# A change to a kernel

A Trainium2 kernel in raw Bass. Each change is traced through the code before it is run; then its result is given, and at the end why.

## The inputs

From the reference program:

~~~python
kernel_name = 'mk_decoder_preln_d2_seqx_r8_778fd9'
~~~

The reference program's inputs, by name, type and shape:

~~~text
x: float32 [128, 64, 128]
ctx_1024: float32 [128, 64, 128]
mask_Bx1xS2_bk0: bool [128, 1, 64]
L0_attn_wq: float32 [128, 128]
L0_attn_bq: float32 [128]
L0_attn_wk: float32 [64, 128]
L0_attn_bk: float32 [64]
L0_attn_wv: float32 [64, 128]
L0_attn_bv: float32 [64]
L0_attn_wo: float32 [128, 128]
L0_attn_bo: float32 [128]
L0_attn_ln_g: float32 [128]
L0_attn_ln_b: float32 [128]
L0_xattn_Wq: float32 [128, 128]
L0_xattn_bq: float32 [128]
L0_xattn_Wk: float32 [128, 128]
L0_xattn_bk: float32 [128]
L0_xattn_Wv: float32 [128, 128]
L0_xattn_bv: float32 [128]
L0_xattn_We: float32 [128, 256]
L0_xattn_be: float32 [128]
L0_ffn_gamma: float32 [128]
L0_ffn_beta: float32 [128]
L0_ffn_w_q: float32 [2048, 128]
L0_ffn_keys: float32 [8, 32, 2, 128]
L0_ffn_key_in: float32 [1024, 128]
L0_ffn_key_out: float32 [1024, 128]
L1_attn_q_w: float32 [128, 128]
L1_attn_q_b: float32 [128]
L1_attn_k_w: float32 [128, 128]
L1_attn_k_b: float32 [128]
L1_attn_v_w: float32 [128, 128]
L1_attn_v_b: float32 [128]
L1_attn_o_w: float32 [128, 128]
L1_attn_o_b: float32 [128]
L1_xattn_W_out: float32 [128, 128]
L1_xattn_scale: float32 []
L1_xattn_log_C: float32 []
L1_ffn_router_w: float32 [128, 8]
L1_ffn_up_w: float32 [8, 128, 512]
L1_ffn_down_w: float32 [8, 512, 128]
~~~

## The kernel

This version passes the check below. Parts that the changes do not touch are left out, as marked.

~~~python
from contextlib import ExitStack
import numpy as np
import concourse.bass as bass
from concourse import mybir
P = 128
SEQ = 64
HEADS = 16
DH = P // HEADS
PAIRS = HEADS // 2
SETS = 2
PER_SET = HEADS // SETS
PARTS = 3
# ... lines 13 to 16 left out
NKEY = 32
BLOCK = 32
PH = 8
TOPK = 8
NEXP = NKEY * NKEY
CHUNKS = NEXP // P
# ... lines 23 to 47 left out
        self.t, self.u, self.pair = t, u, pair
    def now(self, base=0):
        return self.t + (base + 1)
    def before(self, n, base=0):
        return self.t + (base + 1 - n)
# ... lines 53 to 58 left out
def need(eng, sem, value):
    if isinstance(value, int) and value <= 0:
        return
    eng.wait_ge(sem, value)
def tile_col(block, T):
    return block.rearrange("p (t o) -> p t o", o=1)[:, T.t, :]
def staggered(nc, eng, tiles, segments, unrolled=0):
    lag = max(l for l, _ in segments)
    peel = max(lag + 2 + lag % 2, unrolled)
    for s in range(peel):
        for l, seg in segments:
            if s >= l:
                seg(Tile(s - l, (s - l) % 2, (s - l) // 2))
    with nc.Fori(peel // 2, tiles // 2, engines=[eng.engine]) as i:
        for u in range(2):
            for l, seg in segments:
                seg(Tile(2 * i + (u - l), (u - l) % 2, i + (u - l) // 2))
    for s in range(tiles, tiles + lag):
        for l, seg in segments:
            if s - l < tiles:
                seg(Tile(s - l, (s - l) % 2, (s - l) // 2))
def build(nc, x, ctxT, ctx, mask, consts, rows, cols, wq0, wk0, wv0, wo0, xWq, xWk, xWvT, xWeT, wqk, keysT, key_inT,
          key_out, wq1, wk1, wv1, wo1, wout, scal, router, up, down, out):
    NT = x.shape[0] // P
    NG = NT // GROUP
    with ExitStack() as es:
        def sb(name, shape, dt=F32):
            return es.enter_context(nc.sbuf_tensor(name, shape, dt))
        def sem(name):
            return es.enter_context(nc.semaphore(name))
# ... lines 89 to 99 left out
        Mk = sb("Mk", [P, 2 * PH * NKEY])
# ... lines 101 to 128 left out
        ident = C("ident")
        WORK = 19200
        work_space = ExitStack()
        w8 = work_space.enter_context(nc.sbuf_tensor("w8", [P, 2 * NEXP], F32))
# ... lines 133 to 139 left out
        kin = w8[:, 0:NEXP]
        kout = w8[:, 1024:2048].rearrange("p (c d) -> p c d", c=CHUNKS)
        top = [0]
        def carve(n):
            a = top[0]
            top[0] += n
            assert top[0] <= WORK, top[0]
            return work[:, a:a + n]
# ... lines 148 to 170 left out
        rqk = carve(2 * PH * P).rearrange("p (n d) -> p n d", n=2 * PH)
        rkey = carve(2 * PH * NKEY).rearrange("p (n d) -> p n d", n=2 * PH)
# ... lines 173 to 192 left out
        NS = PH * NKEY
        BEST = 2 * PH * TOPK
# ... lines 195 to 198 left out
        DIFF = carve(2 * (BEST + 2 * NS)).rearrange("p (u n) -> p u n", u=2)
        EX = carve(2 * (BEST + 5 * NS)).rearrange("p (u n) -> p u n", u=2)
        V8 = carve(2 * BEST).rearrange("p (u n k) -> p u n k", u=2, k=TOPK)
        CD = carve(PH * PAIRED).rearrange("p (h n) -> p h n", h=PH)
        T8 = carve(2 * PH * TOPK).rearrange("p (u h k) -> p u h k", u=2, k=TOPK)
# ... lines 204 to 218 stand in the diff
        def keys_diff(u):
            return DIFF[:, u, BEST:].rearrange("p (s h k) -> p s h k", s=2, h=PH)
        def keys_of(u):
            return EX[:, u, BEST:BEST + 2 * NS].rearrange("p (s h k) -> p s h k", s=2, h=PH)
        def best_of(u):
            return EX[:, u, 0:BEST].rearrange("p (s h k) -> p s h k", s=2, h=PH)
        def terms_of(u):
            return EX[:, u, BEST + NS:BEST + 5 * NS].rearrange("p (n h k) -> p n h k", n=4, h=PH)
        WIDE_Y, REST, DEEP_X = 1, 2, 3
        FAR = 2.0 ** 100
        NEXT_BELOW = 1.0 - 2.0 ** -24
        chosen_terms = XY[:, 2:6].rearrange("p n h k -> p (n h) k")
# ... lines 231 to 237 stand in the diff
        RING = 2
        SLOTS = 4
        STEPS = 2 * MOE
        AHEAD = 4
# ... lines 242 to 260 left out
        h_up = sb("h_up", [P, RING, 2, WIDE], F32R)
        w_low, d_low = sb("w_low", [P, MOE, HID], F32R), sb("d_low", [P, MOE, HC, P], F32R)
        h_low = sb("h_low", [P, RING, 2, WIDE], F32R)
        assert RING * 2 * WIDE == after_aTg
        sb("routing_work", [P, lg_end - after_aTg])
        a_up, a_low = sb("a_up", [P, 2, WIDE], F32R), sb("a_low", [P, 2, WIDE], F32R)
        gT = sb("gates_turned", [P, 2, WIDE])
        prod, acc, GB = sb("weighted", [P, WIDE]), sb("summed", [P, 2, WIDE]), sb("gates_spread", [P, SLOTS, WIDE])
        assert lg_end + (7 + SLOTS) * WIDE >= attn_end
        w_up, d_up = sb("w_up", [P, MOE, HID], F32R), sb("d_up", [P, MOE, HC, P], F32R)
        assert lg_end + 4 * WIDE + 2 * MOE * HID + (5 + SLOTS) * WIDE <= WORK
        gate_rows = nc.dram_tensor("gate_rows", [NT // QUAD, MOE, WIDE], F32).ap()
        ps = es.enter_context(nc.psum_tensor("ps", [P, 8, 512], F32))
        def bank(b, a, n=P):
            return ps[:, b, a:a + n]
        psS = ps[:, 0:2, :].rearrange("p b (n k) -> p (b n) k", k=SEQ)
        psPT = ps[:, 2:4, :]
        psST = ps[:, 0:2, :]
# ... lines 279 to 285 left out
        psOh = ps[:, 7, 0:PAIRS * 2 * (DH + 1)].rearrange("p (i b d) -> p i b d", i=PAIRS, b=2)
        def group_bank(b, n=P):
            return ps[:, b, 0:GROUP * n].rearrange("p (t d) -> p t d", t=GROUP)
        psE, psVT, psSx, psVx, psAx, psXT, psXO = (group_bank(0), group_bank(1), group_bank(2, SEQ), group_bank(3), group_bank(4),
                                                   group_bank(5), group_bank(6))
        psAg, psYg = [group_bank(4), group_bank(5)], [group_bank(6), group_bank(7)]
        psRg = [group_bank(6, MOE), group_bank(7, MOE)]
        psBN = group_bank(7)
        psTurn, psRoute = group_bank(6), group_bank(6, MOE)
# ... lines 295 to 301 stand in the diff
        psD = [bank(4 + n, 0, WIDE) for n in range(2)]
        gates_of = t64[:, 0:8, :].rearrange("p n t -> p (n t)")[:, 0:2 * QUAD * MOE].rearrange("p (u t n) -> p u t n", u=2, t=QUAD)
        psGT = ps[0:MOE, 7, 0:WIDE]
        psB = bank(7, 0, WIDE).rearrange("p (t d) -> p t d", t=QUAD)
        cTv = cT[:, :].rearrange("p (t b q) -> p t b q", b=2, q=SEQ)
        cTt = cT[:, :].rearrange("p (t d) -> p t d", d=P)
        xTt = xT_all.rearrange("p (t d) -> p t d", d=P)
        cT_quad = cT[:, :].rearrange("p (t d) -> p t d", d=WIDE)
        xs_quad = xs[:, :, :].rearrange("p (s t) d -> p s t d", t=QUAD)
        xs_g, o_g, xT_g, cT_g = by_group(xs), by_group(o_all), by_group(xTt), by_group(cTt)
# ... lines 312 to 322 left out
        phase = sem("phase_ready")
# ... lines 324 to 347 left out
        cand_ready, cand_seen, far_ready, rest_ready, terms_ready = (
            sem("candidates_ready"), sem("candidates_seen"), sem("far_ready"), sem("rest_ready"), sem("terms_ready"))
        rank_seen, keys_turned = sem("rank_seen"), sem("keys_turned")
        less_second, in2_ready, top_ready, hot_ready = (
            sem("less_second"), sem("in_top2_ready"), sem("top_ready"), sem("one_hot_ready"))
# ... lines 353 to 360 stand in the diff
        up_done, hid_ready, h_up_ready, h_split, down_done = (
            sem("up_done"), sem("hidden_ready"), sem("hidden_up_ready"), sem("hidden_split"), sem("down_done"))
        gb_in = [sem(f"gates_spread{n}_in") for n in range(SLOTS)]
        prod_ready, acc_done, back_done, out_ready = sem("prod_ready"), sem("acc_done"), sem("back_done"), sem("out_ready")
        PHASE = dict(attn0=1, norm0=2, out0=3, cross0=4, memory=5, attn1=6, cross1=7, routing=8, experts=9)
# ... lines 366 to 374 left out
        def _(sp):
# ... lines 376 to 390 left out
            for n in range(X_PARTS):
                part = slice(n * NT // X_PARTS, (n + 1) * NT // X_PARTS)
                sp.dma_start(xs[:, part, :], xv[:, part, :]).then_inc(x_in[n], 16)
            for dst, src in loads:
                sp.dma_start(dst, src).then_inc(loaded, 16)
            sp.dma_start(cT[:, :], ctxT).then_inc(ctx_loaded, 16)
            sp.wait_ge(phase, PHASE["norm0"])
            sp.dma_start(kin, key_inT).then_inc(tables, 16)
# ... lines 399 to 404 stand in the diff
            sp.wait_ge(phase, PHASE["cross1"])
            ctx_v, ctxT_v = ctx.rearrange("(t p) d -> t p d", p=P), ctxT.rearrange("p (t c) -> t p c", c=P)
            def ctx_load(T):
                need(sp, vb_ready, T.before(2, ATTN["cross1"]))
                sp.dma_start(ctile[:, T.u, :], ctx_v[T.t]).then_inc(ctx_in[T.u], 16)
            def keys_load(T):
                need(sp, sT_done, T.before(2))
                sp.dma_start(ctx_keys[:, T.u, :], ctxT_v[T.t]).then_inc(keys_in[T.u], 16)
            staggered(nc, sp, NT, [(0, ctx_load), (0, keys_load)])
            ov = out.rearrange("(t p) d -> p t d", p=P)
            def keep_gate_rows(T):
                sp.wait_ge(gT_ready, T.now())
                sp.dma_start(gate_rows[T.t], gT[0:MOE, T.u, :]).then_inc(rows_out, 16)
            def spread_gates(T):
                sp.wait_ge(rows_out, T.step(16, 16))
                for e in range(MOE):
                    need(sp, prod_ready, T.step(MOE, e + 1 - SLOTS))
                    sp.dma_start(GB[:, e % SLOTS, :], gate_rows[T.t, e].unsqueeze(0).to_broadcast([P, WIDE])).then_inc(gb_in[e % SLOTS], 16)
            def store(T):
                sp.wait_ge(out_ready, T.now())
                sp.dma_start(ov.rearrange("p (s t) d -> p s t d", t=QUAD)[:, T.t], xs_quad[:, T.t]).then_inc(stored, 16)
            staggered(nc, sp, NT // QUAD, [(0, keep_gate_rows), (0, spread_gates), (2, store)])
            sp.wait_ge(stored, 16 * (NT // QUAD))
        @block.gpsimd
        def _(pool):
# ... lines 430 to 437 left out
            pool.tensor_tensor(part_rows, ident[:, 0:PARTS], ident[:, SEQ:SEQ + PARTS], ALU.add)
            pool.tensor_copy(bias_parts[:, 0], R("bv0")).then_inc(bias_step, 1)
            pool.wait_ge(bias_step, 1)
            pool.tensor_tensor(bias_rest[:, 0], R("bv0"), bias_parts[:, 0], ALU.subtract).then_inc(bias_step, 1)
# ... lines 442 to 444 left out
            pool.tensor_tensor(bias_rest[:, 1], bias_rest[:, 0], bias_parts[:, 1], ALU.subtract).then_inc(bias_step, 1)
# ... lines 446 to 451 left out
            pool.tensor_tensor(bias_rest[:, 0], bias_rest[:, 0], bias_rest[:, 2], ALU.add).then_inc(bias_step, 1)
            pool.wait_ge(bias_step, 6)
            pool.tensor_tensor(bias_b[:, :], bias_b[:, :], bias_rest[:, 0], ALU.add).then_inc(bias_ready, 1)
# ... lines 455 to 464 left out
            def add_output_bias(T):
                pool.wait_ge(xn_ready, T.now(NORM["attn0"]))
                pool.tensor_tensor(xs[:, T.t, :], xs[:, T.t, :], R("bo0"), ALU.add).then_inc(x_biased, 1)
            pool.wait_ge(phase, PHASE["attn0"])
            staggered(nc, pool, NT, [(0, spread(ATTN["attn0"])), (0, add_output_bias)])
# ... lines 470 to 472 left out
            def moments(T):
# ... lines 474 to 481 left out
                pool.tensor_tensor(total, st[:, :, 1], st[:, :, 4], ALU.add)
                pool.tensor_tensor(apart, st[:, :, 1], st[:, :, 4], ALU.subtract)
                pool.tensor_tensor(square, st[:, :, 2], st[:, :, 5], ALU.add).then_inc(moment_step, 1)
# ... lines 485 to 487 left out
                pool.tensor_scalar(square, square, 1.0 / P, EPS, ALU.mult, ALU.add).then_inc(moment_step, 1)
# ... lines 489 to 491 left out
                pool.tensor_tensor(square, square, apart, ALU.add).then_inc(moment_step, 1)
# ... lines 493 to 499 left out
            staggered(nc, pool, NG, [(0, moments)])
            pool.wait_ge(phase, PHASE["memory"])
            def candidates(T):
# ... lines 503 to 506 left out
                pool.tensor_tensor(CD[:, :, 0:TOP2 * TOPK].rearrange("p h (i j) -> p h i j", i=TOP2),
                                   x[:, :, 0:TOP2].unsqueeze(3).to_broadcast([P, PH, TOP2, TOPK]),
                                   y.unsqueeze(2).to_broadcast([P, PH, TOP2, TOPK]), ALU.mult)
                pool.tensor_tensor(CD[:, :, TOP2 * TOPK:].rearrange("p h (i j) -> p h i j", i=DEEP),
                                   x[:, :, TOP2:].unsqueeze(3).to_broadcast([P, PH, DEEP, TOP2]),
                                   y[:, :, 0:TOP2].unsqueeze(2).to_broadcast([P, PH, DEEP, TOP2]), ALU.mult).then_inc(cand_ready, 1)
            def terms(T):
                u = T.u
# ... lines 515 to 530 stand in the diff
                pool.tensor_tensor(deep, rest, second[:, 1], ALU.mult).then_inc(terms_ready, 1)
# ... lines 532 to 539 stand in the diff
            def ctx_values(T):
                u = T.u
                pool.wait_ge(ctx_in[u], T.pair * 16 + 16)
                need(pool, pv_done, T.before(2, ATTN["cross1"]))
                need(pool, w_split, T.before(LATER + 1))
# ... lines 545 to 557 left out
            def lower_weights(T):
# ... lines 559 to 562 left out
                pool.tensor_tensor(w_low_parts[:, T.t], up_parts[:, T.t], w_up_parts[:, T.t], ALU.subtract)
                pool.tensor_tensor(d_low_parts[:, T.t], down_parts[:, T.t], d_up_parts[:, T.t], ALU.subtract).then_inc(w_split, 1)
            staggered(nc, pool, NT, [(0, ctx_values), (LATER, lower_weights)])
        @block.scalar
        def _(act):
            act.wait_ge(loaded, 16 * N_LOADS)
            act.activation(sc[:, 2:3], sc[:, 1:2], ACT.Exp).then_inc(bound_ready, 1)
            act.activation(maskq_b[:, :], C("mask_q"), ACT.Copy)
            act.activation(maskk_b[:, :, :].rearrange("p g c -> p (g c)"), C("mask_k"), ACT.Copy).then_inc(masks_ready, 1)
            act.wait_ge(folds_done, 1)
            act.activation(small[:, A1, :], bank(0, 0), ACT.Copy)
            act.activation(small[:, A2, :], bank(0, P), ACT.Copy)
            act.activation(sc[:, 30:31], bank(5, 0, 1), ACT.Copy)
            act.activation(Mk[:, :], ps[:, 1, :], ACT.Copy).then_inc(folds_ready, 1)
# ... lines 577 to 579 left out
            def copy_aT(base, projected, projected_base):
                def seg(T):
                    act.wait_ge(aT_raw, T.now(base))
                    need(act, projected, T.before(2, projected_base))
                    act.activation(aT[:, T.u, :], psA, ACT.Copy).then_inc(aT_ready, 1)
# ... lines 585 to 590 left out
            def copy_probsT(base, half):
                def seg(T):
# ... lines 593 to 595 left out
                    act.activation(PT[:, T.u, half * 512:half * 512 + 512], psPT[:, half, :], ACT.Copy).then_inc(turned_ready, 1)
# ... lines 597 to 611 left out
            def copy_v(base):
                def seg(T):
                    act.wait_ge(v_done, T.now(base))
                    need(act, pv_done, T.before(2, base))
                    for h in range(2):
                        part = slice(SEQ * h, SEQ * h + SEQ)
                        ins = act.activation(VBp[part, T.u, :, :, h, 0:DH], psV[part, :].rearrange("p (b i d) -> p b i d", b=2, i=PAIRS), ACT.Copy)
# ... lines 619 to 628 left out
            def copy_oT(base):
                def seg(T):
                    act.wait_ge(oT_done, T.now(base))
                    need(act, y_done, T.before(2, PROJ["cross1"]))
                    act.activation(OT[:, T.u, :], psOT, ACT.Copy).then_inc(oT_ready, 1)
# ... lines 634 to 636 left out
            act.wait_ge(phase, PHASE["attn0"])
            b0 = ATTN["attn0"]
            staggered(nc, act, NT, [(6, copy_probsT(b0, 1)), (5, exps(b0)), (2, copy_aT(NORM["attn0"], v_done, b0)), (0, scaled_rows),
# ... lines 640 to 647 left out
            staggered(nc, act, NG, [(0, squares)])
# ... lines 649 to 653 left out
            staggered(nc, act, NG, [(1, copy_ints)])
            deviations(5)
            act.wait_ge(phase, PHASE["cross0"])
            def copy_xnT(T):
                act.wait_ge(aT_raw, T.now(NORM["cross0"]))
                need(act, e_done, T.before(2))
                act.activation(aTg[:, T.u], psAx, ACT.Copy).then_inc(aT_ready, 1)
# ... lines 661 to 668 left out
            def x_exps(T):
# ... lines 670 to 672 left out
                act.activation(Vt[:, u], psVx, ACT.Copy).then_inc(v_ready, 1)
# ... lines 674 to 680 left out
            def copy_pT(T):
                act.wait_ge(pT_raw, T.now())
                need(act, xo_done, T.before(2))
                act.activation(PBT[:, T.u], psXT, ACT.Copy).then_inc(pT_ready, 1)
# ... lines 685 to 691 left out
            def keep_xT(T):
                act.wait_ge(bn_raw, T.now())
                act.activation(xT_g[:, T.t], psBN, ACT.Copy).then_inc(bn_ready, 1)
            staggered(nc, act, NG, [(1, copy_xnT), (3, copy_pT), (2, x_exps), (1, entangle), (6, keep_xT), (5, normed_rows)])
# ... lines 696 to 698 left out
            act.activation(KI.rearrange("p (j i) -> p i j", j=NKEY), kin.rearrange("p (i j) -> p i j", j=NKEY), ACT.Copy).then_inc(keys_turned, 1)
            deviations(6, 1)
            act.wait_ge(phase, PHASE["memory"])
            def normed(T):
                need(act, sim_done, T.before(2))
                act.activation(xb[:, T.u, :], xTt[:, T.t, :], ACT.Identity, scale=sc[:, 13:14], bias=sc[:, 14:15])\
                    .then_inc(xb_ready, 1)
            def key_exps(T):
# ... lines 707 to 709 left out
                act.activation(EX[:, T.u, 0:BEST + 2 * NS], DIFF[:, T.u], ACT.Exp).then_inc(ex_ready, 1)
            def exps_before_gelu(T):
                if T.u == 1:
                    key_exps(T)
            def exps_after_gelu(T):
                if T.u == 0:
                    key_exps(T)
            def best_one_hot(T):
                act.wait_ge(d_ready, T.now())
                need(act, scaled_ready, T.before(2))
                act.activation(hots[:, :, T.u], keys_diff(T.u), ACT.Relu, scale=FAR, bias=1.0).then_inc(top_ready, 1)
            def scaled_one_hots(T):
                u = T.u
                act.wait_ge(hot_ready, T.now())
                act.wait_ge(rz_ready, T.now())
                need(act, sides_ready, T.before(1))
                for h in range(PH):
                    ins = act.activation(one_hot_sides[:, :, :, h, :], one_hots_of(u)[:, :, :, h, :], ACT.Copy, scale=RZ[:, u, h:h + 1])
                ins.then_inc(scaled_ready, 1)
            def above_floor(T):
                u = T.u
                act.wait_ge(floor_ready, T.now())
                act.wait_ge(terms_ready, T.now())
                need(act, xy_ready, T.before(1))
                for h in range(PH):
# ... lines 735 to 744 stand in the diff
            b1 = ATTN["attn1"]
            staggered(nc, act, NT, [(3, copy_probsT(b1, 1)), (0, copy_aT(NORM["attn1"], v_done, b1)), (5, turned_output), (2, exps(b1)),
                                    (0, copy_k("attn1")), (0, copy_q("attn1")), (1, copy_v(b1)), (2, copy_probsT(b1, 0))])
            deviations(8)
            act.wait_ge(experts_in, 32)
            for e in range(0, MOE, 2):
                act.activation(w_up[:, e:e + 2].rearrange("p e h -> p (e h)"), up_w[:, e:e + 2].rearrange("p e h -> p (e h)"), ACT.Copy)
            for e in range(0, MOE, 2):
                ins = act.activation(d_up[:, e:e + 2].rearrange("p e c d -> p (e c d)"),
                                     down_w[:, e:e + 2].rearrange("p e c d -> p (e c d)"), ACT.Copy)
            ins.then_inc(w_step, 1)
            act.wait_ge(phase, PHASE["cross1"])
# ... lines 757 to 765 left out
            staggered(nc, act, NT, [(2, tanhs), (4, copy_oT(OUTT["cross1"])), (2, bounded_exps)])
            deviations(9)
            act.wait_ge(phase, PHASE["routing"])
            def keep_aT(g, bank):
                act.wait_ge(aT_raw, NORM["routing"] + g + 1)
                act.activation(cT_g[:, g], bank, ACT.Copy).then_inc(aT_ready, 1)
# ... lines 772 to 782 left out
            def upper_half(T, k):
# ... lines 784 to 786 left out
                act.activation(h_up[:, n], hid[n], ACT.Copy).then_inc(h_up_ready, 1)
# ... lines 788 to 798 left out
            staggered(nc, act, NT // QUAD, [(0, of(gelu, 0)), (0, of(upper_half, 0)), (0, between)], unrolled=BESIDE + 1)
        @block.tensor
        def _(pe):
# ... lines 802 to 806 left out
            for n in range(2 * PH):
# ... lines 808 to 812 left out
            def transposed(base, banks):
                def seg(T):
                    pe.wait_ge(xn_ready, T.now(base))
                    need(pe, aT_ready, T.before(len(banks), base))
                    for t in range(GROUP):
                        ins = pe.transpose(banks[T.u % len(banks)][:, t, :], xng[:, T.u, t, :], ident)
                    ins.then_inc(aT_raw, 1)
                return seg
            def transposed_beside_q(name, nbase):
                base = ATTN[name]
                def seg(T):
# ... lines 824 to 827 left out
                    pe.transpose(psA, xn[:, T.u, :], ident).then_inc(aT_raw, 1)
# ... lines 829 to 884 left out
            def scoresT(base):
                def seg(T):
                    u = T.u
                    pe.wait_ge(keys_in[u], T.pair * 16 + 16)
# ... lines 889 to 935 left out
            def outputT(base, nbase):
                def seg(T):
                    pe.wait_ge(o_ready, T.now(base))
                    if base == ATTN["cross1"]:
                        need(pe, oT_ready, T.before(1, OUTT["cross1"]))
                        pe.sem_inc(pe_seen, 1)
                        for b in range(2):
                            for h in range(2):
                                side = slice(SEQ * h, SEQ * h + SEQ)
                                ins = pe.matmul(psOT[side, SEQ * b:SEQ * b + SEQ], O[side, T.u, 0, SEQ * b:SEQ * b + SEQ], ident[side, side],
                                                start=True, stop=True)
                    else:
                        need(pe, oT_ready, T.before(1, OUTT["attn1"]))
                        pe.wait_ge(kc_ready, T.ahead(4, base, NT))
                        ins = pe.transpose(psOT1, O[:, T.u, 0], ident)
# ... lines 951 to 963 left out
            pe.wait_ge(phase, PHASE["attn0"])
            pe.wait_ge(bias_ready, 1)
            n0 = NORM["attn0"]
            staggered(nc, pe, NT, [(0, transposed_beside_q("attn0", n0)), (2, project_v("attn0", n0, small[:, WV0, :], bias_b)),
                                   (1, project_q("attn0", n0, wq0_s)), (4, values_of_pairs(b0)), (3, probsT(b0, 0)),
                                   (0, project_k("attn0", n0, wk0_s)), (3, probsT(b0, 1)), (1, scores(b0, False))])
            pe.wait_ge(phase, PHASE["out0"])
# ... lines 971 to 976 left out
            staggered(nc, pe, NG, [(1, transposed(NORM["out0"], psAg)), (2, project_ints)])
            pe.wait_ge(phase, PHASE["cross0"])
# ... lines 979 to 986 left out
            def x_scores(T):
# ... lines 988 to 997 left out
                for t in range(GROUP):
                    ins = pe.transpose(psVx[:, t, :], VT[:, u, t, :], ident)
                ins.then_inc(v_raw, 1)
            def x_probsT(T):
                pe.wait_ge(p_ready, T.now())
                need(pe, pT_ready, T.before(1))
                for t in range(GROUP):
                    ins = pe.transpose(psXT[:, t, :], PB[:, T.u, t, :], ident)
# ... lines 1006 to 1013 left out
            def turn_rows_bn(T):
                pe.wait_ge(bn_xn, T.now())
                need(pe, bn_ready, T.before(1))
                for t in range(GROUP):
                    ins = pe.transpose(psBN[:, t, :], yg[:, T.u, t, :], ident)
                ins.then_inc(bn_raw, 1)
            staggered(nc, pe, NG, [(2, x_scores), (1, transposed(NORM["cross0"], [psAx])), (6, turn_rows_bn), (3, x_probsT), (1, entangled),
                                   (3, x_values)])
            pe.wait_ge(phase, PHASE["memory"])
            pe.wait_ge(tables, 16 * (1 + P // NKEY))
            pe.wait_ge(keys_turned, 1)
            def key_scores(T):
                pe.wait_ge(xb_ready, T.now())
                need(pe, d_ready, T.before(1))
                need(pe, back_ready, T.before(5))
# ... lines 1029 to 1036 stand in the diff
                pe.wait_ge(sides_ready, T.now())
                need(pe, back_ready, T.before(1))
                pe.sem_inc(pe_seen, 1)
                for n in range(BLOCK):
                    for g in range(P // BLOCK):
# ... lines 1042 to 1060 stand in the diff
            staggered(nc, pe, NT, [
                (7, out_project(oT_ready, OUTT["attn1"], PROJ["attn1"], lambda u: OT[:, u, :], small[:, WO1, :], (vb_ready, 4, b1))),
                (4, values_of_pairs(b1)), (2, project_v("attn1", n1, small[:, WV1, :], None)), (3, probsT(b1, 0)), (5, outputT(b1, n1)),
                (0, transposed_beside_q("attn1", n1)), (3, probsT(b1, 1)), (1, scores(b1, True)), (0, project_k("attn1", n1, wk1_s[:, :])),
                (0, project_q("attn1", n1, wq1_s[:, :]))])
            b2 = ATTN["cross1"]
            pe.wait_ge(phase, PHASE["cross1"])
            n2 = NORM["cross1"]
            def place_q(T):
                pe.wait_ge(xn_ready, T.now(n2))
                need(pe, aT_ready, T.before(1, n2))
                pe.transpose(psXQ, xn[:, T.u, :], ident).then_inc(aT_raw, 1)
            staggered(nc, pe, NT, [
                (5, out_project(oT_ready, OUTT["cross1"], PROJ["cross1"], lambda u: OT[:, u, :], small[:, WOUT, :])), (3, values_of_heads(b2)),
                (0, place_q), (1, scoresT(b2)), (3, outputT(b2, n2))])
            pe.wait_ge(phase, PHASE["routing"])
            def turn_rows(g, bank):
                pe.wait_ge(xn_ready, NORM["routing"] + g + 1)
                for t in range(GROUP):
                    ins = pe.transpose(bank[:, t, :], cT_g[:, g, t, :], ident)
# ... lines 1081 to 1117 left out
            def turn_gates(T):
# ... lines 1119 to 1121 left out
                for t in range(QUAD):
                    ins = pe.transpose(psGT[:, t * P:t * P + P], gates_of[:, T.u, t, :], ident)
# ... lines 1124 to 1136 left out
            def back(T):
# ... lines 1138 to 1140 left out
                for t in range(QUAD):
                    ins = pe.transpose(psB[:, t, :], acc[:, T.u, t * P:t * P + P], ident)
# ... lines 1143 to 1162 left out
            staggered(nc, pe, NT // QUAD, [(1, ups(0)), (2, downs(STEPS - 2)), (1, ups(1)), (2, downs(STEPS - 1)), (1, turn_first), (0, turn_later),
                                           (1, between(2, 10)), (2, back), (1, between(10, STEPS))])
        @block.vector
        def _(dve):
            seen = [0]
            def rsqrt(dst, src, width=NT):
                seen[0] += 1
                dve.tensor_scalar(t64[:, 0, 0:width], src, EPS, None, ALU.add).then_inc(var_ready, 1)
# ... lines 1171 to 1276 left out
            dve.sem_inc(phase, 1)
            def quantised_rows(T):
# ... lines 1279 to 1281 left out
                dve.tensor_scalar(xn[:, u, :], xn[:, u, :], MAGIC, -MAGIC, ALU.add, ALU.add).then_inc(xn_step, 1)
# ... lines 1283 to 1314 left out
            def less_maxima(base, g):
                def seg(T):
# ... lines 1317 to 1319 left out
                    dve.tensor_tensor(set_of(PQ, T.u, g), psS[:, heads, :],
                                      mx[:, T.u, heads].unsqueeze(2).to_broadcast([P, PER_SET, SEQ]), ALU.subtract).then_inc(less_max, 1)
# ... lines 1322 to 1342 left out
            def add_output(T):
                dve.wait_ge(y_done, T.now(PROJ["cross1"]))
                dve.tensor_tensor(xs[:, T.t, :], psXY, xs[:, T.t, :], ALU.add).then_inc(y_used, 1)
            def biased_output(T):
                need(dve, res_ready, T.before(2))
                dve.wait_ge(y_done, T.now(PROJ["attn1"]))
                dve.tensor_tensor(ytmp[:, T.u, :], psY, R("bo1"), ALU.add).then_inc(y_used, 1)
            def add_biased(T):
                dve.wait_ge(y_used, T.now(PROJ["attn1"]))
                dve.tensor_tensor(xs[:, T.t, :], xs[:, T.t, :], ytmp[:, T.u, :], ALU.add).then_inc(res_ready, 1)
# ... lines 1353 to 1365 left out
            dve.sem_inc(phase, 1)
# ... lines 1367 to 1388 left out
            dve.sem_inc(phase, 1)
            quant_g, back_g = group_cols(s_in[:, 0, :]), group_cols(s_in[:, 1, :])
            def quantised_output(T):
                u = T.u
                need(dve, aT_raw, T.before(2, NORM["out0"]))
                for t in range(GROUP):
                    ins = dve.tensor_scalar(xng[:, u, t, :], o_g[:, T.t, t, :], quant_g[:, T.t, t:t + 1], MAGIC, ALU.mult, ALU.add)
                ins.then_inc(xn_ready, 1)
            def scaled_projection(T):
                dve.wait_ge(y_done, T.now(PROJ["out0"]))
                for t in range(GROUP):
                    ins = dve.scalar_tensor_tensor(out=xs_g[:, T.t, t, :], in0=psYg[T.u][:, t, :], scalar=back_g[:, T.t, t:t + 1],
                                                   in1=xs_g[:, T.t, t, :], op0=ALU.mult, op1=ALU.add)
# ... lines 1402 to 1408 left out
            staggered(nc, dve, NG, [(0, quantised_output), (2, scaled_projection), (3, stats_of_added)])
# ... lines 1410 to 1413 left out
            dve.sem_inc(phase, 1)
            def x_maxima(T):
# ... lines 1416 to 1420 left out
                dve.tensor_tensor(SX[:, u], psSx, xden[:, 0, u, :].unsqueeze(2).to_broadcast([P, GROUP, SEQ]), ALU.subtract)\
                    .then_inc(nmx_ready, 1)
            def x_sums(T):
                u = T.u
                dve.wait_ge(p_ready, T.now())
                dve.tensor_reduce(xden[:, 1, u, :], PB[:, u], X, ALU.add).then_inc(rden_ready, 1)
                dve.wait_ge(rden_ready, T.now())
                dve.reciprocal(xden[:, 2, u, :], xden[:, 1, u, :]).then_inc(xrec_ready, 1)
            def add_cross(T):
# ... lines 1430 to 1432 left out
                for t in range(GROUP):
                    ins = dve.scalar_tensor_tensor(out=xs_g[:, T.t, t, :], in0=psXO[:, t, :], scalar=xden[:, 2, u, t:t + 1],
                                                   in1=xs_g[:, T.t, t, :], op0=ALU.mult, op1=ALU.add)
# ... lines 1436 to 1444 left out
            staggered(nc, dve, NG, [(2, x_maxima), (7, feature_stats), (3, x_sums), (4, add_cross), (0, normed_groups(NORM["cross0"]))])
# ... lines 1446 to 1453 left out
            dve.tensor_tensor(sc[:, 14:15], K("beta"), sc[:, 29:30], ALU.subtract)
            dve.drain()
            dve.sem_inc(phase, 1)
            sim = psSim.rearrange("p (n k) -> p n k", k=NKEY)
            def top_keys(T):
# ... lines 1459 to 1461 left out
                for n in range(2 * PH):
                    ins = dve.max(V8[:, T.u, n, :], sim[:, n, :])
                ins.then_inc(v8_ready, 1)
            def less_best(T):
# ... lines 1466 to 1469 left out
                dve.tensor_tensor(keys_diff(u), sim.rearrange("p (s h) k -> p s h k", s=2), top.to_broadcast([P, 2, PH, NKEY]),
                                  ALU.subtract).then_inc(d_ready, 1)
            def best_less(T):
# ... lines 1473 to 1476 left out
                dve.tensor_tensor(best_diff(u), best, best[:, :, :, 0:1].to_broadcast([P, 2, PH, TOPK]), ALU.subtract)\
                    .then_inc(best_less_ready, 1)
            def top_pairs(T):
# ... lines 1480 to 1482 left out
                for h in range(PH):
                    ins = dve.max(T8[:, T.u, h, :], CD[:, h, :])
                ins.then_inc(t8_ready, 1)
            def pair_floors(T):
# ... lines 1487 to 1489 left out
            def pair_sums(T):
                need(dve, rz_ready, T.before(2))
                dve.wait_ge(t8_ready, T.now())
                dve.tensor_reduce(Z[:, T.u, :], T8[:, T.u], X, ALU.add).then_inc(z_ready, 1)
            def pair_shares(T):
                need(dve, scaled_ready, T.before(2))
                dve.wait_ge(z_ready, T.now())
                dve.reciprocal(RZ[:, T.u, :], Z[:, T.u, :]).then_inc(rz_ready, 1)
            def chosen(T):
# ... lines 1499 to 1503 left out
            def turn_sides(T):
                dve.wait_ge(xy_ready, T.now())
                dve.wait_ge(scaled_ready, T.now())
                need(dve, spread_done, T.before(2))
                dve.transpose(XT[:, T.u], x_side)
# ... lines 1509 to 1521 stand in the diff
            def stats_with_memory(T):
# ... lines 1523 to 1530 stand in the diff
            bias_columns("bq1", "bk1")
            dve.drain()
            dve.sem_inc(phase, 1)
            b1 = ATTN["attn1"]
            staggered(nc, dve, NT, [(0, normed_beside_spread(NORM["attn1"])), (5, head_sums(b1)), (8, add_biased), (5, normalised(b1, OUTT["attn1"])),
# ... lines 1536 to 1541 left out
            dve.sem_inc(phase, 1)
# ... lines 1543 to 1562 left out
            staggered(nc, dve, NT, [(0, normed_rows(NORM["cross1"])), (1, spread_queries), (5, add_output), (5, stats_of_sum), (3, normalised_heads)])
            row_moments()
            rsqrt(rs[:, :], var)
            dve.sem_inc(phase, 1)
            def normed_in_place(g):
                for t in range(GROUP):
                    ins = dve.tensor_scalar(cT_g[:, g, t, :], xs_g[:, g, t, :], mean_g[:, g, t:t + 1], rs_g[:, g, t:t + 1],
                                            ALU.subtract, ALU.mult)
# ... lines 1571 to 1577 left out
            def less_largest(tiles):
                n = tiles.stop - tiles.start
                dve.drain()
                dve.tensor_tensor(le[:, tiles], lg[:, tiles], l8[:, tiles, 0:1].to_broadcast([P, n, MOE]), ALU.subtract).then_inc(lg_less_max, 1)
                dve.tensor_tensor(lw[:, tiles], lg[:, tiles], l8[:, tiles, MOE_K - 1:MOE_K].to_broadcast([P, n, MOE]), ALU.is_ge)
            def shares(n, tiles):
# ... lines 1584 to 1588 left out
                dve.tensor_reduce(lz[:, 0, tiles], lw[:, tiles], X, ALU.add)
# ... lines 1590 to 1594 left out
            def halves(T):
# ... lines 1596 to 1600 left out
                dve.tensor_tensor(a_low[:, u, :], cT_quad[:, T.t, :], a_up[:, u, :].bitcast(F32), ALU.subtract).then_inc(a_split, 1)
# ... lines 1602 to 1631 left out
            def lower_half(T, k):
# ... lines 1633 to 1635 left out
                dve.tensor_tensor(h_low[:, n], hid[n], h_up[:, n].bitcast(F32), ALU.subtract).then_inc(h_split, 1)
            def added(T, e):
# ... lines 1638 to 1641 left out
                else:
                    dve.tensor_tensor(acc[:, T.u, :], acc[:, T.u, :], prod[:, :], ALU.add).then_inc(acc_done, 1)
# ... lines 1644 to 1661 left out
            def add_experts(T):
                dve.wait_ge(back_done, T.now())
                dve.tensor_tensor(xs_quad[:, T.t], xs_quad[:, T.t], psB, ALU.add).then_inc(out_ready, 1)
# ... lines 1665 to 1740 left out
~~~

## The check

Each version is built for the chip and then run in the instruction-level simulator with its race detector on. The run must end, and the outputs must be finite and agree with the reference within bounds. A version can fail by a data race, a semaphore race, a deadlock, NaN or inf, wrong values, a read of memory that it has not written, or a refusal by the build. The simulator fills memory that was never written with NaN and refuses most reads of bytes that still belong to an earlier tile.

## Change 1, to the kernel above

~~~diff
--- before.py
+++ after.py
@@ -204,15 +204,16 @@
         Z = carve(2 * PH).rearrange("p (u h) -> p u h", u=2)
         FLOOR = carve(2 * PH).rearrange("p (u h) -> p u h", u=2)
         RZ = carve(2 * PH).rearrange("p (u h) -> p u h", u=2)
-        hots = carve(3 * 2 * NS).rearrange("p (r s h k) -> p s r h k", r=3, s=2, h=PH)
-        IN2 = hots[:, :, 2]
+        hots = carve(4 * 2 * NS).rearrange("p (r s h k) -> p s r h k", r=4, s=2, h=PH)
+        IN2 = [hots[:, :, 2 + u] for u in range(2)]
         KI = carve(NEXP)
         sides = carve(8 * NS)
         XY = sides.rearrange("p (k n h) -> p n h k", n=8, h=PH)
         XT = carve(2 * NEXP).rearrange("p (u k t) -> p u k t", u=2, k=NKEY)
         YT = carve(2 * NEXP).rearrange("p (u k t) -> p u k t", u=2, k=NKEY)
         WT = carve(NEXP)
-        HT = carve(2 * NEXP).rearrange("p (u c d) -> p u c d", u=2, c=CHUNKS)
+        HT = carve(2 * NEXP).rearrange("p (u n) -> p u n", u=2)
+        XH = carve(2 * P).rearrange("p (u d) -> p u d", u=2)
         HG = w8[:, 0:NEXP].rearrange("p (c d) -> p c d", c=CHUNKS)
         def best_diff(u):
             return DIFF[:, u, 0:BEST].rearrange("p (s h k) -> p s h k", s=2, h=PH)
@@ -231,7 +232,7 @@
         one_hot_sides = sides.rearrange("p (k a r h) -> p a r h k", a=4, r=2, h=PH)[:, 0:4:3]
         x_side, y_side = [sides.rearrange("p (k a n) -> p k a n", k=NKEY, a=4)[:, :, a:4:2] for a in range(2)]
         def one_hots_of(u):
-            return hots[:, :, u:3:2 - u]
+            return hots[:, :, u:4:2]
         HC = HID // P
         QUAD = 4
         WIDE = QUAD * P
@@ -295,7 +296,7 @@
         psW = ps[:, 0:2, :].rearrange("p q (k t) -> p q k t", k=NKEY)
         psABOVE = ps[:, 2:4, :].rearrange("p q (n h k) -> p (q n) h k", n=2, h=PH)
         psG = ps[:, 4:6, :].rearrange("p b (c d) -> p (b c) d", d=P)
-        psH = ps[:, 6:8, :].rearrange("p b (c d) -> p (b c) d", d=P)
+        psH = ps[:, 6:8, :]
         psM = bank(4, 0)
         psSim = ps[:, 0, :]
         psU = [ps[:, 2 * n:2 * n + 2, :] for n in range(RING)]
@@ -353,8 +354,9 @@
         scaled_ready, best_less_ready = sem("scaled_one_hots_ready"), sem("best_less_ready")
         share_ready, xy_ready, sides_ready, spread_done, back_ready, back_turned = (
             sem("share_ready"), sem("xy_ready"), sem("sides_ready"), sem("spread_done"), sem("back_ready"), sem("back_turned"))
-        h_done, h_ready, hg_ready, m_done = sem("h_done"), sem("h_ready"), sem("hg_ready"), sem("m_done")
+        h_done, h_ready, gated_ready, hg_ready, m_done = sem("h_done"), sem("h_ready"), sem("gated_ready"), sem("hg_ready"), sem("m_done")
         y_used_x, y_used_m = sem("xout_used"), sem("memory_used")
+        raw_in = [sem("raw_tile0_in"), sem("raw_tile1_in")]
         lg_done, lg_ready, lg_less_max, le_ready = sem("lg_done"), sem("lg_ready"), sem("lg_less_max"), sem("le_ready")
         a_step, a_split, w_step, w_split = sem("a_step"), sem("a_split"), sem("w_step"), sem("w_split")
         g_turned, gT_ready, g_ready, rows_out = sem("gates_turned_done"), sem("gates_turned_ready"), sem("gates_taken"), sem("gate_rows_out")
@@ -399,6 +401,11 @@
             for j in range(P // NKEY):
                 sp.dma_start(kout[NKEY * j:NKEY * j + NKEY], key_out.rearrange("(a c j) d -> j a c d", a=NKEY, c=CHUNKS)[j])\
                     .then_inc(tables, 16)
+            sp.wait_ge(phase, PHASE["memory"])
+            def raw_tile(T):
+                need(sp, h_done, T.before(2))
+                sp.dma_start(XH[:, T.u, :], xTt[:, T.t, :]).then_inc(raw_in[T.u], 16)
+            staggered(nc, sp, NT, [(0, raw_tile)])
             sp.wait_ge(phase, PHASE["attn1"])
             sp.dma_start(up_w, up.rearrange("e p h -> p e h")).then_inc(experts_in, 16)
             sp.dma_start(down_w, down.rearrange("e (c p) d -> p e c d", p=P)).then_inc(experts_in, 16)
@@ -515,16 +522,15 @@
                 x, y = keys_of(u)[:, 0], keys_of(u)[:, 1]
                 second = best_of(u)[:, :, :, 1:2].to_broadcast([P, 2, PH, NKEY])
                 rest, deep, wide = [terms_of(u)[:, n] for n in (REST, DEEP_X, WIDE_Y)]
-                need(pool, hot_ready, T.before(1))
-                need(pool, scaled_ready, T.before(1))
-                pool.tensor_tensor(IN2, keys_of(u), second, ALU.subtract).then_inc(less_second, 1)
+                need(pool, scaled_ready, T.before(2))
+                pool.tensor_tensor(IN2[u], keys_of(u), second, ALU.subtract).then_inc(less_second, 1)
                 pool.tensor_tensor(wide, y, second[:, 0], ALU.mult)
                 pool.wait_ge(less_second, T.now())
                 pool.sem_inc(rank_seen, 1)
-                pool.tensor_scalar(IN2, IN2, 0.0, None, ALU.is_ge).then_inc(in2_ready, 1)
+                pool.tensor_scalar(IN2[u], IN2[u], 0.0, None, ALU.is_ge).then_inc(in2_ready, 1)
                 pool.wait_ge(in2_ready, T.now())
                 pool.sem_inc(rank_seen, 1)
-                pool.tensor_scalar(rest, IN2[:, 0], -1.0, 1.0, ALU.mult, ALU.add).then_inc(far_ready, 1)
+                pool.tensor_scalar(rest, IN2[u][:, 0], -1.0, 1.0, ALU.mult, ALU.add).then_inc(far_ready, 1)
                 pool.wait_ge(far_ready, T.now())
                 pool.tensor_tensor(rest, rest, x, ALU.mult).then_inc(rest_ready, 1)
                 pool.wait_ge(rest_ready, T.now())
@@ -532,8 +538,13 @@
             def second_one_hot(T):
                 pool.wait_ge(far_ready, T.now())
                 pool.wait_ge(top_ready, T.now())
-                pool.tensor_tensor(IN2, IN2, hots[:, :, T.u], ALU.subtract).then_inc(hot_ready, 1)
-            staggered(nc, pool, NT, [(0, candidates), (1, second_one_hot), (0, terms)])
+                pool.tensor_tensor(IN2[T.u], IN2[T.u], hots[:, :, T.u], ALU.subtract).then_inc(hot_ready, 1)
+            def gated(T):
+                u = T.u
+                pool.wait_ge(h_ready, T.now())
+                pool.wait_ge(back_ready, T.now())
+                pool.tensor_tensor(HT[:, u], WT, HT[:, u], ALU.mult).then_inc(gated_ready, 1)
+            staggered(nc, pool, NT, [(0, candidates), (1, second_one_hot), (0, terms), (3, gated)])
             pool.wait_ge(phase, PHASE["attn1"])
             staggered(nc, pool, NT, [(0, spread(ATTN["attn1"]))])
             pool.wait_ge(phase, PHASE["cross1"])
@@ -735,10 +746,14 @@
                     ins = act.activation(psABOVE[:, :, h, :], terms_of(u)[:, :, h, :], ACT.Relu, scale=FAR, bias=FLOOR[:, u, h:h + 1])
                 ins.then_inc(share_ready, 1)
             def hidden(T):
-                need(act, hg_ready, T.before(2))
+                need(act, back_turned, T.before(2))
                 act.wait_ge(h_done, T.now())
-                act.activation(HT[:, T.u], psH, ACT.Gelu).then_inc(h_ready, 1)
-            staggered(nc, act, NT, [(0, normed), (2, exps_before_gelu), (5, hidden), (2, exps_after_gelu), (2, best_one_hot), (3, above_floor),
+                act.activation(HT[:, T.u].rearrange("p (b n) -> p b n", b=2), psH, ACT.Gelu).then_inc(h_ready, 1)
+            def copy_gated(T):
+                act.wait_ge(back_turned, T.now())
+                need(act, m_done, T.before(1))
+                act.activation(HG, psG, ACT.Copy).then_inc(hg_ready, 1)
+            staggered(nc, act, NT, [(0, normed), (2, exps_before_gelu), (5, hidden), (2, exps_after_gelu), (2, best_one_hot), (6, copy_gated), (3, above_floor),
                                     (3, scaled_one_hots)])
             deviations(7)
             act.wait_ge(phase, PHASE["attn1"])
@@ -1029,8 +1044,9 @@
                 pe.matmul(psSim, xb[:, T.u, :], Mk[:, :], start=True, stop=True).then_inc(sim_done, 1)
             def hidden(T):
                 need(pe, h_ready, T.before(1))
-                for c in range(CHUNKS):
-                    ins = pe.matmul(psH[:, c, :], KI[:, c * P:c * P + P], xTt[:, T.t, :], start=True, stop=True)
+                pe.wait_ge(raw_in[T.u], T.pair * 16 + 16)
+                for b in range(2):
+                    ins = pe.matmul(psH[:, b, :], XH[:, T.u, :], KI[:, b * WIDE:b * WIDE + WIDE], start=True, stop=True)
                 ins.then_inc(h_done, 1)
             def spread_heads(T):
                 pe.wait_ge(d_ready, T.ahead(4, 0, NT))
@@ -1042,19 +1058,19 @@
                         rows = slice(BLOCK * g, BLOCK * g + BLOCK)
                         ins = pe.matmul(psW[rows, n // 16, :, n % 16], XT[rows, T.u, :, n], YT[rows, T.u, :, n], start=True, stop=True)
                 ins.then_inc(spread_done, 1)
-            def turn_weights(T):
-                pe.wait_ge(back_ready, T.now())
+            def turn_gated(T):
+                pe.wait_ge(gated_ready, T.now())
                 need(pe, hg_ready, T.before(1))
                 need(pe, y_used_m, T.before(1))
                 for c in range(CHUNKS):
-                    ins = pe.transpose(psG[:, c, :], WT[:, c * P:c * P + P], ident)
+                    ins = pe.transpose(psG[:, c, :], HT[:, T.u, c * P:c * P + P], ident)
                 ins.then_inc(back_turned, 1)
             def mixed(T):
                 pe.wait_ge(hg_ready, T.now())
                 for c in range(CHUNKS):
                     ins = pe.matmul(psM, HG[:, c, :], kout[:, c, :], start=c == 0, stop=c == CHUNKS - 1)
                 ins.then_inc(m_done, 1)
-            staggered(nc, pe, NT, [(6, mixed), (0, key_scores), (4, hidden), (5, turn_weights), (4, spread_heads)])
+            staggered(nc, pe, NT, [(7, mixed), (0, key_scores), (6, turn_gated), (4, hidden), (4, spread_heads)])
             b1 = ATTN["attn1"]
             pe.wait_ge(phase, PHASE["attn1"])
             n1 = NORM["attn1"]
@@ -1509,13 +1525,8 @@
                 dve.transpose(YT[:, T.u], y_side).then_inc(sides_ready, 1)
             def turn_back(T):
                 dve.wait_ge(spread_done, T.now())
-                need(dve, back_turned, T.before(1))
+                need(dve, gated_ready, T.before(1))
                 dve.transpose(WT, psW.rearrange("p q k t -> p k q t")).then_inc(back_ready, 1)
-            def gated(T):
-                dve.wait_ge(h_ready, T.now())
-                dve.wait_ge(back_turned, T.now())
-                need(dve, m_done, T.before(1))
-                dve.tensor_tensor(HG, psG, HT[:, T.u], ALU.mult).then_inc(hg_ready, 1)
             def add_memory(T):
                 dve.wait_ge(m_done, T.now())
                 dve.tensor_tensor(xs[:, T.t, :], psM, xs[:, T.t, :], ALU.add).then_inc(y_used_m, 1)
@@ -1523,8 +1534,8 @@
                 dve.wait_ge(y_used_m, T.now())
                 dve.sem_inc(x_seen, 1)
                 dve.bn_stats(st_all[:, T.t, :], xs[:, T.t, :])
-            staggered(nc, dve, NT, [(2, top_pairs), (0, top_keys), (2, pair_floors), (2, pair_sums), (7, stats_with_memory), (0, less_best), (3, chosen), (5, gated),
-                                    (3, turn_sides), (4, turn_back), (5, add_memory), (2, pair_shares), (0, best_less)])
+            staggered(nc, dve, NT, [(2, top_pairs), (0, top_keys), (2, pair_floors), (2, pair_sums), (8, stats_with_memory), (0, less_best), (3, chosen),
+                                    (3, turn_sides), (4, turn_back), (6, add_memory), (2, pair_shares), (0, best_less)])
             row_moments()
             rsqrt(rs[:, :], var)
             blank_values("vones_pairs")
~~~

### Trace

1. The hunks in order:
- `hots` goes from 3 to 4 planes; `IN2` becomes a list of two; `HT` becomes flat `[P,2,1024]`; `XH` `[P,2,128]` is new.
- `one_hots_of` slices `u:4:2`.
- `psH` is banks 6 and 7 as `[P,2,512]`.
- Semaphores `gated_ready` and `raw_in[0..1]` are added.
- SP gains `raw_tile`.
- Pool `terms` and `second_one_hot` use `IN2[u]` with a relaxed wait; Pool gains `gated` at lag 3.
- ACT `hidden` waits on `back_turned`; ACT gains `copy_gated` at lag 6.
- PE `hidden` swaps its operands; `turn_weights` becomes `turn_gated` at lag 6; `mixed` goes to lag 7.
- DVE `turn_back` waits on `gated_ready`; DVE `gated` is gone; `add_memory` is at lag 6 and stats at lag 8.

2. Space. With NS=256 and BEST=128, the visible carves from `DIFF` on are 1280+2816+256+128+48+2048+1024+2048+2048+2048+1024+2048+256, or 17072 floats, plus `CD`. The limit is 19200. Growth is 512+256 floats. `CD` and lines 195 to 198 are not fully given, so the total cannot be closed; the visible part leaves 2128 floats.

3. One-hot planes. `hots[:, :, u:4:2]` gives r=0,2 for u=0 and r=1,3 for u=1. `IN2[u]` is r=2+u. Top plane first, second plane next, as the old slices 0,2 and 1,2 did. The indices match.

4. Reuse of `IN2[u]`. `terms(t)` waits `scaled_ready` for t-2. `scaled_one_hots(t-2)` reads planes u and u+2 and had waited `hot_ready(t-2)`, so both the Pool in-place write and the ACT read are over. For t=0,1 the need is skipped; for t=2 it is 1. `second_one_hot(t-1)` touches the other plane, so dropping its wait exposes nothing.

5. Does the relaxed wait also uncover `terms_of(u)`? Its visible reader is `above_floor(t-2)`, which precedes `scaled_one_hots(t-2)` in ACT's strict FIFO, so `scaled_ready` covers it. The old wait on t-1 additionally implied `sides_ready(t-2)` and thus `xy_ready(t-2)`, which matters if `chosen` reads the terms. The body of `chosen` is left out. `terms_of(u)` plane 0 is the y key half, and `key_exps(t)` rewrites that half in `EX[:, u, 0:BEST+2*NS]`. At ACT step t+2 no printed wait orders this after `chosen(t-2)`, so such a guard would sit in lines 707 to 709. Pool's use of the keys must follow `ex_ready(t)`, which would inherit it. No printed line shows a race, though this place is not fully closed.

6. `XH`. SP waits phase memory, then `need(sp, h_done, T.before(2))`, then loads slot u. PE waits `raw_in[T.u]` for pair*16+16: tile 0 gives 16, tile 2 gives 32, tile 15 gives 128. The DMA for t+2 cannot start until `h_done(t)`, and PE passed its wait before that matmul. So only one DMA per semaphore is in flight, and the full 16 is required, as the Trainium skill's DMA page demands. The source `xT_g` is written by ACT `keep_xT`, before `keys_turned` and `deviations(6, 1)` in ACT's queue; the DVE phase follows that statistics exchange. No memory-phase code shown writes `xTt`.

7. Arithmetic and layout. Before, `psH[:, c]` was KI chunk transposed times x: experts by tokens. Now stationary `XH` is features by tokens and moving KI is 512 columns, giving tokens by experts in one full bank per matmul. `WT` is also tokens by experts, since its chunks used to be transposed before meeting `HT` chunk by chunk. Both use the same c*P+n column numbering. The product transposed into `psG[:, c]` is experts by tokens, what `HG[:, c]` held. Values agree.

8. Operands. Pool `gated` reads `WT` and `HT` and writes `HT`, all SBUF. Core k works on its own partitions. ACT reads `psG`, two fp32 banks, and writes SBUF `HG`. `HG` aliases `kin`, whose last reader is the earlier KI copy on ACT. All legal.

9. Buffer hazards.
- `HT[u]`: ACT `hidden(t)` waits `back_turned(t-2)`, after Pool's in-place write and PE's read.
- `WT`: `turn_back(t)` waits `gated_ready(t-1)`.
- `HG`: `copy_gated(t)` waits `m_done(t-1)`.
- `psG`: `turn_gated(t)` waits `hg_ready(t-1)` and `y_used_m(t-1)`. The second matters because `psM` is bank 4, inside `psG`. `mixed(t)` waits `hg_ready(t)`, after the ACT read of bank 4.
- `psH`: PE waits `h_ready(t-1)`.
Each reader of these shared banks is excluded.

10. Is there a cycle? At common step s, PE runs `mixed(s-7)`, `key_scores(s)`, `turn_gated(s-6)`, `hidden(s-4)`, `spread_heads(s-4)`. Take s=12. `mixed(5)` needs `hg_ready(5)`, ACT step 11. `turn_gated(6)` needs `y_used_m(5)`, DVE step 11, which waits for `mixed(5)`, already issued ahead of it. It also needs Pool `gated(6)` at Pool trip 9, behind `terms(9)`; that needs `ex_ready(9)` from ACT step 11, and `back_ready(6)` from DVE step 10. `copy_gated(6)` at ACT step 12 needs `turn_gated(6)` and `mixed(5)`, both available.

11. DVE `turn_back(7)` at step 11 needs `gated_ready(6)`: Pool trip 9, `h_ready(6)` at ACT step 11, fed by PE step 10. `key_scores(12)` needs `back_ready(7)` and `d_ready(11)`, both before `add_memory(5)` in DVE step 11. `spread_heads(8)` needs `d_ready(12)`, issued in DVE step 12 before `add_memory(6)`, which waits for PE step 13. ACT `scaled_one_hots(8)` at step 11 needs Pool `second_one_hot(8)`, ahead of `gated(6)` in trip 9. No edge returns.

12. Ends. Trip 0 skips every before() wait. In the tail PE drains `mixed(NT-1)` last, DVE `add_memory(NT-1)` waits for it, then stats. The attn1 phase increment follows, and the final `m_done` covers Pool, ACT, `XH` and `HT`.

13. KI moves up by 512 floats and is filled before phase memory. Which earlier buffer lies there is in left-out carves; the printed lines show no conflict.

14. The weighing: no fault follows from printed code. The riskiest new access is PE reading `XH`, closed by `pe.wait_ge(raw_in[T.u], T.pair * 16 + 16)` with SP's `h_done` wait. What remains is the hidden guard of step 5 and the KI shift. The forecast is a pass.

Verdict before the run: it passes the check (chance of passing: 77 in 100).

### Result

The version passed the check. It also gave the right result on a Trainium2 chip.

## Why change 1 passed

A near version deadlocked:

~~~text
DeadlockException: Deadlock detected!
simulate(): machine quiescent with 7 timeline(s) still parked — deadlock:
  Core 0: ACT waits for PE, PE waits for ACT.
  The program has branches, so an instruction said to be still to come may never run.
  Core 0: ACT is stuck at I-2082 (Activation, kernel.py:755): back_turned (Sem216) is 0 and must be >= 1. PE I-4900 (Matmult, kernel.py:1066) would add 1, but comes 10 instructions after I-4889, where PE is stuck; 11 more instructions would add to it.
[cut]
~~~

From that version to this one:

~~~diff
--- before.py
+++ after.py
@@ -754,5 +754,5 @@
                 need(act, m_done, T.before(1))
                 act.activation(HG, psG, ACT.Copy).then_inc(hg_ready, 1)
-            staggered(nc, act, NT, [(0, normed), (6, copy_gated), (2, exps_before_gelu), (5, hidden), (2, exps_after_gelu), (2, best_one_hot), (3, above_floor),
+            staggered(nc, act, NT, [(0, normed), (2, exps_before_gelu), (5, hidden), (2, exps_after_gelu), (2, best_one_hot), (6, copy_gated), (3, above_floor),
                                     (3, scaled_one_hots)])
             deviations(7)
@@ -1071,5 +1071,5 @@
                     ins = pe.matmul(psM, HG[:, c, :], kout[:, c, :], start=c == 0, stop=c == CHUNKS - 1)
                 ins.then_inc(m_done, 1)
-            staggered(nc, pe, NT, [(7, mixed), (0, key_scores), (4, hidden), (6, turn_gated), (4, spread_heads)])
+            staggered(nc, pe, NT, [(7, mixed), (0, key_scores), (6, turn_gated), (4, hidden), (4, spread_heads)])
             b1 = ATTN["attn1"]
             pe.wait_ge(phase, PHASE["attn1"])
~~~

The riskiest place is the loop between ACT and PE at common step 6. The printed waits form these links:
- ACT `copy_gated(0)` waits `back_turned` >= 1, which PE `turn_gated(0)` supplies.
- PE `hidden(2)` waits `h_ready` >= 2, which ACT `hidden(1)` supplies, also at ACT step 6.

In the near version ACT issued `(6, copy_gated)` before `(5, hidden)`, and PE issued `(4, hidden)` before `(6, turn_gated)`. Each queue therefore held its supplier behind its own wait. The message fits: ACT is stuck with `back_turned` at 0, and PE I-4900 comes after I-4889, where PE is stuck. I-4889 is likely `hidden(2)`; the message does not name its semaphore.

Here ACT issues `(5, hidden)` first. `hidden(1)` needs only `h_done(1)` from PE step 5, its `back_turned` need being skipped. PE issues `(6, turn_gated)` before `(4, hidden)`. `turn_gated(0)` needs `gated_ready(0)`, which rests on `h_ready(0)` from ACT step 5 and `back_ready(0)` from DVE step 4. Neither edge leads back. Each swap alone was not run.

The deciding rule is from the code: in the order of two queues, no wait may precede the increment that the other queue needs in order to release it.

The trace in hindsight. The forecast was right. Steps 10 and 11 decided it, but they never follow the closest loop: at s=12 PE `hidden(8)` needs `h_ready(7)` from ACT `hidden(7)`, also step 12, which `(5, hidden)` ahead of `(6, copy_gated)` puts before the `back_turned` wait. Step 10 calls the inputs of `copy_gated(6)` "both available" without placing these two segments in order.

Steps 2, 5 and 13 rested on left-out lines. The build settles the space total. The clean run reported no race for `chosen` or the shifted `KI` in the simulator, and the chip gave the right result.

To carry over. When a segment that waits on another engine is added to two staggered in-order queues, write out one common step on both engines and check that on at least one of the two engines the increment for the other comes before its own wait on the other.
